# A change to a kernel

A Trainium2 kernel in raw Bass. Each change is traced through the code before it is run; then its result is given, and at the end why.

## The inputs

The reference program's inputs, by name, type and shape:

~~~text
x: float32 [4, 1024, 256]
ctx_1024: float32 [4, 77, 256]
L0_ffn_gate_w: float32 [16, 256]
L0_ffn_gate_b: float32 [16]
L0_ffn_We1: float32 [16, 256, 128]
L0_ffn_be1: float32 [16, 128]
L0_ffn_We2: float32 [16, 128, 256]
L0_ffn_be2: float32 [16, 256]
L0_ffn_We3: float32 [16, 256, 128]
L0_ffn_be3: float32 [16, 128]
L0_ffn_ws1: float32 [256, 256]
L0_ffn_bs1: float32 [256]
L0_ffn_ws2: float32 [256, 256]
L0_ffn_bs2: float32 [256]
L0_ffn_ws3: float32 [256, 256]
L0_ffn_bs3: float32 [256]
~~~

## The kernel

This version passes the check below. Parts that the changes do not touch are left out, as marked.

~~~python
import concourse.bass as bass
from concourse import mybir
ALU = mybir.AluOpType
ACT = mybir.ActivationFunctionType
AX = mybir.AxisListType
F32 = mybir.dt.float32
BF16 = mybir.dt.bfloat16
I32 = mybir.dt.int32
P = 128
QUAD = 32
B, S, D = 4, 1024, 256
CTX = 77
KC = D // P
CH = S // QUAD
W = CH + 1
CUT = 16
PARTS = ((0, CUT), (CUT, 40), (40, CTX))
NT = CTX + QUAD - 1
MASK_CUTS = (72, 36, 12, 0)
MASK_HALF = 36
TILES = B * S // P
TOK = B * S
E = 16
G = 4
I = 128
MS = 2
SLOT_TILES = (2 * TOK + E * (P - 1)) // P
SPARE_TILES = 16
RG = TOK + P
ROW = D + 2
WD = D + 2
XW = D + E
DUMP = 2 * TOK
BIG = 1e30
TINY = 1.2e-38
EPS = 1e-5
ROUND = 1.5 * 2.0 ** 23
GT = 8
EARLY = 6
CONSTS = 9
def build(nc, x, ctx, gate_w, gate_b, we1, be1, we2, be2, we3, be3, ws1, bs1, ws2, bs2, ws3, bs3, out):
    def sb(name, shape, dt=F32):
        return nc.alloc_sbuf_tensor(name, shape, dt)
    def ps(name, shape, dt=F32):
        return nc.alloc_psum_tensor(name, shape, dt)
    def sem(name):
        return nc.alloc_semaphore(name)
    cost_skew = nc.dram_tensor("cost_skew", (P, NT * W), F32, kind="Internal").ap()
    mask_skew = nc.dram_tensor("mask_skew", (P, NT * CH), BF16, kind="Internal").ap()
    slot_rows = nc.dram_tensor("slot_rows", (E * RG + SPARE_TILES * P, ROW), F32, kind="Internal").ap()
    results = nc.dram_tensor("results", (DUMP, D), F32, kind="Internal").ap()
    top = [(nc.sbuf_base + 63) // 64 * 64]
    def size(shape, dt):
        n = 2 if dt is BF16 else 4
        for k in shape[1:]:
            n *= k
        return (n + 31) // 32 * 32
    def place(name, shape, dt=F32, at=None):
        cursor = top if at is None else at
        off = cursor[0]
        cursor[0] = off + size(shape, dt)
        assert cursor[0] <= nc.sbuf_usable_end, (name, cursor[0])
        return nc.alloc_sbuf_tensor_at(name, shape, dt, offset=off)
    ident = place("ident", [P, P])
    identb = place("identb", [P, P], BF16)
    ones = place("ones", [P, QUAD])
    stats = place("stats", [P, CH, 6])
    sm = place("sm", [P, 10, CH])
# ... lines 69 to 77 left out
    w2 = place("w2", [P, E, WD])
    sw1 = place("sw1", [P, KC, MS * I])
    sw3 = place("sw3", [P, KC, MS * I])
    sw2 = place("sw2", [P, MS, D])
    sb1 = place("sb1", [P, MS])
    sb3 = place("sb3", [P, MS])
    gwT = place("gwT", [P, KC, E])
    gb = place("gb", [P, E])
    fill = place("fill", [P, ROW])
    before = place("before", [P, P], BF16)
    onesb = place("onesb", [P, P], BF16)
    base_e = place("base_e", [P, E], BF16)
    ids = place("ids", [P, TILES])
# ... lines 91 to 98 left out
    bs2_rows = place("bs2_rows", [P, D], BF16)
# ... lines 100 to 102 left out
    R = place("R", [P, NT + 1, W])
    m_at = top[0]
    M = place("M", [P, NT, W])
# ... lines 106 to 108 left out
    F = place("F", [P, NT, W])
    v_at = top[0]
    V = place("V", [P, NT + 1, W], BF16)
# ... lines 112 to 114 left out
    A = place("A", [P, NT + 1, W], BF16)
# ... lines 116 to 163 left out
    stage = place("stage", [P, TILES, ROW], at=cursor)
# ... lines 165 to 167 left out
    silu = place("silu", [P, 2, MS, 512], at=cursor)
# ... lines 169 to 176 left out
    psT = [[ps(f"psT{h}{c}", [P, 4, P]) for c in range(KC)] for h in range(2)]
# ... lines 178 to 192 left out
    psZ = [[psT[1][j][:, :, :].rearrange("p a b -> p (a b)") for j in range(2)], [psC[j][:, :] for j in range(2)]]
    def z_bank(g, j):
        return psZ[0 if g < 2 else 1][j]
    w13f = w13[:, :, :, :].rearrange("p c e i -> p (c e i)")
    w2f = w2[:, :, :].rearrange("p e d -> p (e d)")
    b2f = b2[:, :, :].rearrange("p e d -> p (e d)")
    def live(i, c):
        return not isinstance(i, int) or 0 <= 8 * i + c < SLOT_TILES
    def head(i, c):
        return isinstance(i, int) and 8 * i + c < 0
    def load_expert(eng, regs, i, c):
        eng.reg_load(regs[c % 4], etab[0:1, bass.ds(8 * i + c, 1)])
    def expert(eng, regs, c):
        return eng.snap(regs[c % 4], min_val=0, max_val=(E - 1) * WD)
    LOOPS = (SLOT_TILES - 16) // 8
    def pipeline(eng, step):
        for c in range(-1, 15):
            step(0, c)
        with eng.Fori(1, LOOPS + 1) as i:
            for c in range(7, 15):
                step(i, c)
        for c in range(8 * LOOPS + 15, SLOT_TILES + 3):
            step(0, c)
# ... lines 216 to 266 left out
    x2_turned = sem("x2_turned")
    x2T_ready = sem("x2T_ready")
    shifted = sem("shifted")
    expd = sem("expd")
# ... lines 271 to 294 left out
    h_ready = sem("h_ready")
    silu_ready = sem("silu_ready")
    act_ready = sem("act_ready")
    z_ready = sem("z_ready")
    z_used = sem("z_used")
    x_turned = sem("x_turned")
    xT_copied = sem("xT_copied")
    h_done = sem("h_done")
    w_act = sem("w_act")
    w_dve = sem("w_dve")
    silu_done = sem("silu_done")
    gated = sem("gated")
    y_done = sem("y_done")
    y_read = sem("y_read")
    id_copied = sem("id_copied")
    combined = sem("combined")
    etab_ready = sem("etab_ready")
    shared_small = sem("shared_small")
    tail_in = [sem(f"tail_in{i}") for i in range(4)]
    scattered = sem("scattered")
    split_step = sem("split_step")
    xs_loaded = [sem(f"xs_loaded{i}") for i in range(4)]
    res_out = [sem(f"res_out{i}") for i in range(8)]
    zeros_ready = sem("zeros_ready")
    bs2_loaded = sem("bs2_loaded")
    passed = sem("passed")
    xk_dram = x.rearrange("b (c k) d -> (b c) k d", k=CH)
    xn_dram = x.rearrange("b (t p) d -> p (b t) d", p=P)
    results_in = results.rearrange("(p t w) d -> p t w d", t=TILES, w=2)
    out_nat = out.rearrange("b (t p) d -> p (b t) d", p=P)
    with nc.Block() as block:
        @block.sync
        def _(sp):
# ... lines 328 to 332 left out
            for n in range(0, NT, 16):
                k = min(16, NT - n)
                sp.dma_start(cost_skew[:, n * W:(n + k) * W], zeros[:, 0:k * W]).then_inc(pads_zeroed, 16)
            sp.wait_ge(pads_zeroed, 16 * ((NT + 15) // 16))
            for part, (lo, hi) in enumerate(PARTS):
                sp.wait_ge(cost_ready[part], 1)
                for b in range(B):
                    dst = bass.AP(tensor=cost_skew.tensor, offset=(b * QUAD * NT + lo) * W,
                                  ap=[[(NT + 1) * W, QUAD], [1, (hi - lo) * W]])
                    sp.dma_start(dst, cost[QUAD * b:QUAD * b + QUAD, lo:hi, :].rearrange("p i w -> p (i w)")
                                 ).then_inc(cost_out, 16)
                sp.wait_ge(cost_out, 16 * B * (part + 1))
# ... lines 345 to 358 left out
            sp.dma_start(sw3[:, :, :], ws3.rearrange("(c p) i -> p c i", p=P)).then_inc(shared_small, 16)
            sp.dma_start(sw2[:, :, :], ws2.rearrange("(c p) d -> p c d", p=P)).then_inc(shared_small, 16)
            with nc.allow_non_contiguous_dma(reason="two columns of biases"):
                sp.dma_start(sb1[:, :], bs1.rearrange("(m p) -> p m", p=P)).then_inc(shared_small, 16)
                sp.dma_start(sb3[:, :], bs3.rearrange("(m p) -> p m", p=P)).then_inc(shared_small, 16)
            sp.dma_start(gb[:, :], gate_b.partition_broadcast(P)).then_inc(shared_small, 16)
            sp.dma_start(bs2b[:, :], bs2.partition_broadcast(P)).then_inc(bs2_loaded, 16)
# ... lines 366 to 372 left out
            def read_rows(lo, hi):
                for b in range(B):
                    src = bass.AP(tensor=mask_skew.tensor, offset=(b * QUAD * NT + lo) * CH,
                                  ap=[[(NT + 1) * CH, QUAD], [1, (hi - lo) * CH]])
                    sp.dma_start(maskU[QUAD * b:QUAD * b + QUAD, lo:hi, :].rearrange("p i w -> p (i w)"),
                                 src).then_inc(mask_in, 16)
            for part, lo in enumerate(MASK_CUTS):
# ... lines 380 to 393 left out
            sp.dma_start(b2[:, :, 0:D], be2.partition_broadcast(P)).then_inc(biases_loaded, 16)
            def load_slots(i, u):
                sp.reg_load(sp_row[u], rowtab[0:1, bass.ds(4 * i + u, 1)])
                at = sp.snap(sp_row[u], min_val=0, max_val=E * RG + (SPARE_TILES - 1) * P)
                sp.dma_start(xs[:, u, :], slot_rows[bass.ds(at, P), :]).then_inc(xs_loaded[u], 16)
            def load_later(i, u):
                sp.wait_ge(x_turned, 4 * i + u - 3)
                sp.wait_ge(id_copied, 4 * i + u - 3)
                load_slots(i, u)
            sp.wait_ge(etab_ready, 1)
            sp.wait_ge(spare_filled, 16 * SPARE_TILES)
            sp.wait_ge(filled, 16 * E)
            sp.wait_ge(scattered, 16 * 2 * TILES)
            for u in range(4):
                load_slots(0, u)
            with sp.Fori(1, SLOT_TILES // 4) as i:
                for u in range(4):
                    load_later(i, u)
            for u in range(SLOT_TILES % 4):
                load_later(SLOT_TILES // 4, u)
            for u in range(8):
                sp.wait_ge(res_out[u], 16 * len(range(u, SLOT_TILES, 8)))
            def load_results(g):
                sp.dma_start(back[:, g % 4, :, :, :], results_in[:, 4 * g:4 * g + 4, :, :]).then_inc(tail_in[g % 4], 16)
            for g in range(4):
# ... lines 419 to 426 left out
        def _(pool):
# ... lines 428 to 433 left out
            pool.affine_select(out=ident[:, :], in_=ident[:, :], compare_op=ALU.not_equal, fill=1.0, base=0,
                               pattern=[[-1, P]], channel_multiplier=1).then_inc(const_ready, 1)
            pool.memset(bs2_rows[:, :], 0.0).then_inc(bs2_zeroed, 1)
            pool.memset(onesb[:, :], 1.0).then_inc(pool_step, 1)
            pool.memset(before[:, :], 1.0).then_inc(pool_step, 1)
            pool.memset(low_e[:, :, :], TINY).then_inc(pool_step, 1)
# ... lines 440 to 444 left out
            pool.iota(rev_e[:, :], [[-1, E]], base=E, channel_multiplier=0,
                      allow_small_or_imprecise_dtypes=True).then_inc(const_ready, 1)
            pool.iota(first_row[:, :], [[RG, E]], base=0, channel_multiplier=0,
                      allow_small_or_imprecise_dtypes=True).then_inc(const_ready, 1)
            for n, (lo, each) in enumerate(((0, TOK // (P // 2)), (P // 2, P // (P // 2)))):
                pool.wait_ge(const_ready, 6 + n)
                pool.iota(base_e[lo:lo + P // 2, :], [[each, E]], base=0, channel_multiplier=0,
                          allow_small_or_imprecise_dtypes=True).then_inc(const_ready, 1)
            pool.wait_ge(const_ready, 8)
            pool.iota(ids[:, :], [[2, TILES]], base=0, channel_multiplier=2 * TILES,
                      allow_small_or_imprecise_dtypes=True).then_inc(const_ready, 1)
            pool.memset(fill[:, 0:D], 0.0).then_inc(fill_ready, 1)
            pool.iota(fill[:, D:ROW], [[1, 2]], base=DUMP, channel_multiplier=1,
                      allow_small_or_imprecise_dtypes=True).then_inc(fill_ready, 1)
            pool.wait_ge(ctx_loaded, 16)
            pool.tensor_copy(ctx_rest[:, :, :], ctx_sb[:, :, :])
# ... lines 461 to 481 left out
                if part == 0:
                    ins.then_inc(split_step, 1)
            ins.then_inc(parts_ready, 2)
            pool.wait_ge(mask_turned, 4)
            pool.iota(tile_no[:, :], [[1, SLOT_TILES]], base=0, channel_multiplier=0,
                      allow_small_or_imprecise_dtypes=True).then_inc(tables_ready, 1)
            pool.wait_ge(tables_ready, 1)
            pool.iota(tile_row[:, :], [[P, SLOT_TILES]], base=0, channel_multiplier=1,
                      allow_small_or_imprecise_dtypes=True).then_inc(tables_ready, 1)
            for T in range(TILES):
                pool.wait_ge(routed, T // GT + 1)
                pool.wait_ge(staged, T + 1)
                for w in range(2):
                    pool.indirect_dma_start(
                        out=slot_rows, out_offset=bass.IndirectOffsetOnAxis(ap=slot[:, w, T:T + 1], axis=0),
                        in_=stage[:, T, :], in_offset=None).then_inc(scattered, 16)
            def send(i, u):
                pool.wait_ge(y_read, 8 * i + u + 1)
                pool.sem_inc(passed, 1)
                pool.indirect_dma_start(
                    out=results, out_offset=bass.IndirectOffsetOnAxis(ap=idx[:, u:u + 1], axis=0),
                    in_=ys[:, u, :], in_offset=None, bounds_check=DUMP - 1,
                    oob_is_err=False).then_inc(res_out[u], 16)
            with pool.Fori(0, SLOT_TILES // 8) as i:
                for u in range(8):
                    send(i, u)
            for u in range(SLOT_TILES % 8):
                send(SLOT_TILES // 8, u)
        @block.scalar
        def _(act):
# ... lines 512 to 520 left out
            def copy_turned(n):
                act.wait_ge(turned, n + 1)
                if n >= 2:
                    act.wait_ge(dist_ready, n - 1)
                for c in range(KC):
                    ins = act.activation(xT[:, n % 2, c, :, :], psT[n % 2][c][:, :, :], ACT.Copy)
                ins.then_inc(xT_act, 1)
            def inverse_std(h):
                s = slice(CH // 2 * h, CH // 2 * (h + 1))
                act.wait_ge(var_ready, h + 1)
                act.activation(sm[:, 3, s], sm[:, 2, s], ACT.Ln).then_inc(log_ready, 1)
                act.wait_ge(log_ready, h + 1)
                act.activation(sm[:, 1, s], sm[:, 3, s], ACT.Exp, scale=-0.5).then_inc(std_ready, 1)
            def scaled(n):
                act.wait_ge(dist_ready, n + 1)
                act.wait_ge(norm_ready, n // 4 + 1)
                for k in range(4 * n, 4 * n + 4):
                    ins = act.activation(cost[:, :, 1 + k], psD[n % 2][:, k % 4, 0:CTX], ACT.Identity,
                                         scale=sm[:, 1, k:k + 1], bias=sm[:, 9, k:k + 1])
                ins.then_inc(dist_act, 1)
# ... lines 541 to 593 left out
            act.wait_ge(const_ready, CONSTS)
            act.activation(stage[:, :, D:D + 1], ids[:, :].unsqueeze(2), ACT.Copy).then_inc(ids_staged, 1)
            def turned2(n):
                act.wait_ge(x2_turned, n + 1)
                lo = n % 2 * 2 * P
                act.activation(x2T[:, n // 2, :, lo:lo + 2 * P],
                               psD[0][:, :, :].rearrange("p (c u) t -> p c (u t)", c=KC),
                               ACT.Copy).then_inc(x2T_ready, 1)
            def stage_tile(T):
                act.activation(stage[:, T, 0:D], xk[:, T, 0:D], ACT.Identity, scale=sm[:, 1, T:T + 1],
                               bias=sm[:, 4, T:T + 1]).then_inc(staged, 1)
            def exponentials(g):
                act.wait_ge(shifted, g + 1)
                act.activation(orig[:, GT * g:GT * g + GT, :], t1[:, :, :], ACT.Exp).then_inc(expd, 1)
            def shared_silu_half(g, m):
                act.wait_ge(h_ready, 2 * g + m + 1)
                if g >= 2:
                    act.wait_ge(z_ready, 2 * (g - 1))
                act.activation(silu[:, g % 2, m, :], psT[m][0][:, :, :].rearrange("p a b -> p (a b)"), ACT.Silu,
                               bias=sb1[:, m:m + 1]).then_inc(silu_ready, 1)
            act.wait_ge(shared_small, 96)
            for g in range(TILES // GT):
# ... lines 616 to 662 left out
        def _(pe):
# ... lines 664 to 686 left out
            def warm_up(n):
                for _ in range(n):
                    pe.matmul(psT[1][1][:, :, :].rearrange("p a b -> p (a b)"), onesb[:, :],
                              onesb[:, :].unsqueeze(1).to_broadcast([P, 4, P]), start=True, stop=True)
            def turn(n):
                h = n % 2
                pe.wait_ge(x_loaded[n // 2], 16)
                if n >= 2:
                    pe.wait_ge(xT_act, n - 1)
                for c in range(KC):
                    for k in range(4):
                        mm = pe.transpose(psT[h][c][:, k, :], xc[:, 4 * n + k, c * P:(c + 1) * P], ident[:, :])
                mm.then_inc(turned, 1)
# ... lines 700 to 730 left out
            def turn_nat(n):
                if n >= 2:
                    pe.wait_ge(nat_copied, n - 1)
                for c in range(KC):
                    for k in range(4):
                        mm = pe.transpose(psT[n % 2][c][:, k, :], xk[:, 4 * n + k, c * P:(c + 1) * P], ident[:, :])
                mm.then_inc(nat_turned, 1)
            def gate(n):
                pe.wait_ge(nat_copied, n + 1)
                for k in range(4):
                    for c in range(KC):
                        mm = pe.matmul(psL[:, 4 * n + k, :], xT[:, n % 2, c, k, :], gwT[:, c, :],
                                       start=(c == 0), stop=(c == KC - 1))
                mm.then_inc(x_gated, 1)
# ... lines 745 to 756 left out
            pe.wait_ge(bs2_step, 1)
            pe.matmul(psB, ident[:, :], bs2b[:, :], start=True, stop=False)
            pe.matmul(psB, minus[:, :], bs2_part[:, 0, :], start=False, stop=True).then_inc(bs2_left, 1)
            pe.wait_ge(bs2_step, 2)
            pe.matmul(psB, ident[:, :], bs2b[:, :], start=True, stop=False)
            pe.matmul(psB, minus[:, :], bs2_part[:, 0, :], start=False, stop=False)
            pe.matmul(psB, minus[:, :], bs2_part[:, 1, :], start=False, stop=True).then_inc(bs2_left, 1)
            pe.wait_ge(const_ready, CONSTS)
            pe.wait_ge(nat_copied, 8)
# ... lines 766 to 768 left out
            for q in range(4):
                dst = psT[q // 2][q % 2][0:CTX, :, :].rearrange("p a b -> p (a b)").bitcast(BF16)
                for k in range(8):
                    mm = pe.transpose(dst[:, k * P:(k + 1) * P], maskU[:, :, 8 * q + k], identb[:, :])
                mm.then_inc(mask_turned, 1)
            def gather(T):
                if T % GT == 0:
                    pe.wait_ge(maskT_ready, T // GT + 1)
                    pe.wait_ge(maskT_act, T // GT + 1)
                if T >= 2:
                    pe.wait_ge(x2_ready, T - 1)
                b, j = T // 8, T % 8
                lhs = maskT[:, 32 * b + 4 * j:32 * b + 4 * j + 4, :].rearrange("i p k -> i (p k)")
                for part in range(3):
                    mm = pe.matmul(psC[T % 2][:, 0:XW], lhs, ctx_parts[:, part, b, :], start=(part == 0), stop=(part == 2))
                mm.then_inc(gathered, 1)
            def turn2(n):
                pe.wait_ge(staged, 2 * n + 2)
                if n:
                    pe.wait_ge(x2T_ready, n)
                else:
                    pe.wait_ge(x_gate_ready, 1)
                for u in range(2):
                    for c in range(KC):
                        mm = pe.transpose(psD[0][:, 2 * c + u, :], stage[:, 2 * n + u, c * P:(c + 1) * P], ident[:, :])
                mm.then_inc(x2_turned, 1)
            def ranks(g):
                pe.wait_ge(oh_ready, g + 1)
                out_ = psR[:, GT * g:GT * g + GT, :]
                pe.matmul(out_, before[:, :], ohb[:, GT * g:GT * g + GT, :], start=True, stop=False)
                pe.matmul(out_, onesb[:, :], base_e[:, :].unsqueeze(1).to_broadcast([P, GT, E]), start=False, stop=False)
                if g:
                    pe.matmul(out_, onesb[:, :], prevb[:, g, :].unsqueeze(1).to_broadcast([P, GT, E]),
                              start=False, stop=False)
                for t in range(GT - 1):
                    later = GT - 1 - t
                    mm = pe.matmul(psR[:, GT * g + t + 1:GT * g + GT, :], onesb[:, :],
                                   ohb[:, GT * g + t, :].unsqueeze(1).to_broadcast([P, later, E]),
                                   start=False, stop=(t == GT - 2))
                mm.then_inc(ranked, 1)
            def shared_h(g, m):
                if g == 0:
                    pe.wait_ge(maskT_ready, B)
                    pe.wait_ge(maskT_act, B)
                elif m == 0 or g > 2:
                    pe.wait_ge(act_ready, 2 * g - 1 + m)
                else:
                    pe.wait_ge(z_used, 2 * g)
                for w, ps_ in ((sw1, psT[m][0]), (sw3, psT[m][1])):
                    for c in range(KC):
                        mm = pe.matmul(ps_[:, :, :].rearrange("p a b -> p (a b)"), w[:, c, m * P:(m + 1) * P],
                                       x2T[:, g, c, :], start=(c == 0), stop=(c == KC - 1))
                mm.then_inc(h_ready, 1)
            def shared_z(g):
                pe.wait_ge(act_ready, 2 * g + 2)
                for j in range(2):
                    if g == 2:
                        pe.wait_ge(x2_ready, TILES)
                        pe.wait_ge(fill_rows_ready, 2)
                    elif g > 2:
                        pe.wait_ge(z_used, 2 * (g - 1) + j + 1)
                    for u in range(2):
                        z = z_bank(g, j)[:, u * D:(u + 1) * D]
                        pe.matmul(z, onesb[0:3 * QUAD, :], bs2_rows[0:3 * QUAD, :], start=True, stop=False)
                        for m in range(MS):
                            mm = pe.matmul(z, silu[:, g % 2, m, (2 * j + u) * P:(2 * j + u + 1) * P], sw2[:, m, :],
                                           start=False, stop=(m == MS - 1))
                    mm.then_inc(z_ready, 1)
            pe.wait_ge(parts_ready, 3)
            pe.wait_ge(shared_small, 96)
            pe.wait_ge(bs2_split, 1)
            for T in range(GT + 5):
                gather(T)
            warm_up(6)
            for n in range(4):
                turn2(n)
            ranks(0)
            for T in range(GT + 5, 2 * GT):
                gather(T)
            for g in range(1, TILES // GT):
                n = GT * (g + 1)
                more = n < TILES
                if more:
                    gather(n)
                    gather(n + 1)
                if g >= 2:
                    shared_z(g - 2)
                pe.wait_ge(x2T_ready, 2 * g)
                shared_h(g - 1, 0)
                if more:
                    gather(n + 2)
                    gather(n + 3)
                turn2(4 * g)
                turn2(4 * g + 1)
                shared_h(g - 1, 1)
                turn2(4 * g + 2)
                turn2(4 * g + 3)
                ranks(g)
                if more:
                    for T in range(n + 4, n + GT):
                        gather(T)
            pe.wait_ge(totals_ready, 1)
            pe.wait_ge(x2_ready, TILES)
            pe.matmul(psN, onesb[:, :], prevb[:, TILES // GT, :], start=True, stop=True).then_inc(counted, 1)
            pe.wait_ge(x2T_ready, TILES // 2)
            for g in range(TILES // GT - 1, EARLY):
                shared_h(g, 0)
                shared_z(g - 1)
                shared_h(g, 1)
            shared_z(EARLY - 1)
            pe_expert = [pe.alloc_register(f"pe_expert{u}") for u in range(4)]
            def pe_step_of(i, c):
                q = 8 * i + c
                if live(i, c + 1):
                    r = c + 1
                    pe.wait_ge(xs_loaded[r % 4], 16 * (2 * i + r // 4 + 1))
                    if not head(i, r - 2):
# ... lines 886 to 902 left out
                if live(i, c - 1):
                    e = expert(pe, pe_expert, c - 1)
                    pe.wait_ge(gated, q)
                    if not head(i, c - 3):
                        pe.wait_ge(y_read, q - 2)
                    pe.matmul(psY[(c - 1) % 2], hgT[:, (c - 1) % 2, :], w2f[:, bass.ds(e, D)],
                              start=True, stop=True).then_inc(y_done, 1)
            pe.wait_ge(etab_ready, 1)
            pe.wait_ge(expert_weights_loaded, 112)
            pe.wait_ge(z_used, 2 * EARLY)
            pipeline(pe, pe_step_of)
            pe.wait_ge(y_read, SLOT_TILES)
            for g in range(EARLY, 8):
                for m in range(MS):
                    shared_h(g, m)
                shared_z(g)
        @block.vector
        def _(dve):
            done = [0]
            def link(ins):
                done[0] += 1
                ins.then_inc(dve_step, 1)
                dve.wait_ge(dve_step, done[0])
            def start(ins):
                done[0] += 1
                ins.then_inc(dve_step, 1)
            def settle():
                dve.wait_ge(dve_step, done[0])
            def variance(s, ready):
                me, m2e, mo, m2o = (stats[:, s, i] for i in (1, 2, 4, 5))
                dve.tensor_tensor(sm[:, 6, s], m2e, m2o, ALU.add)
                link(dve.tensor_tensor(sm[:, 5, s], me, mo, ALU.subtract))
                link(dve.tensor_tensor(sm[:, 5, s], sm[:, 5, s], sm[:, 5, s], ALU.mult))
                link(dve.scalar_tensor_tensor(out=sm[:, 6, s], in0=sm[:, 5, s], scalar=D / 4.0, in1=sm[:, 6, s],
                                              op0=ALU.mult, op1=ALU.add))
                dve.tensor_scalar(sm[:, 2, s], sm[:, 6, s], 1.0 / D, EPS, ALU.mult, ALU.add).then_inc(ready, 1)
            def minus_mean(s):
                link(dve.tensor_tensor(sm[:, 7, s], stats[:, s, 1], stats[:, s, 4], ALU.add))
                dve.tensor_scalar(sm[:, 0, s], sm[:, 7, s], -0.5, None, ALU.mult)
            def half(h):
                return slice(CH // 2 * h, CH // 2 * (h + 1))
            def statistics(g):
                dve.wait_ge(x_loaded[g], 16)
                for k in range(8 * g, 8 * g + 8):
                    ins = dve.bn_stats(stats[:, k, :], xc[:, k, :])
                start(ins)
            def inverse_root(s):
                v, r, t = sm[:, 2, s], sm[:, 1, s], sm[:, 8, s]
                link(dve.tensor_tensor(t, r, r, ALU.mult))
                link(dve.tensor_tensor(t, t, v, ALU.mult))
                link(dve.tensor_scalar(t, t, -0.5, 1.5, ALU.mult, ALU.add))
                link(dve.tensor_tensor(r, r, t, ALU.mult))
            def norms(h):
                s = half(h)
                r, t = sm[:, 1, s], sm[:, 8, s]
                dve.wait_ge(std_ready, h + 1)
                inverse_root(s)
                link(dve.tensor_tensor(t, r, r, ALU.mult))
                dve.tensor_tensor(sm[:, 9, s], sm[:, 6, s], t, ALU.mult).then_inc(norm_ready, 1)
            def squared(n):
                dve.wait_ge(dist_ready, n + 1)
                dve.wait_ge(norm_ready, n // 4 + 1)
                for k in range(4 * n, 4 * n + 4):
                    ins = dve.tensor_scalar(cost[:, :, 1 + k], psD[n % 2][:, k % 4, 0:CTX], sm[:, 1, k:k + 1],
                                            sm[:, 9, k:k + 1], ALU.mult, ALU.add)
                ins.then_inc(dist_dve, 1)
            dve.wait_ge(const_ready, 2)
            dve.tensor_copy(identb[:, :], ident[:, :]).then_inc(parts_ready, 1)
            dve.tensor_reduce(first_chunk[:, :], ident[:, 0:P:QUAD], AX.X, ALU.add)
            link(dve.tensor_reduce(last_chunk[:, :], ident[:, QUAD - 1:P:QUAD], AX.X, ALU.add))
            link(dve.memset(cost[:, :, 0:1], BIG))
            link(dve.tensor_scalar(cost[:, :, 0:1], cost[:, :, 0:1], first_chunk[:, :], None, ALU.mult))
            link(dve.memset(cost[:, 0, 0:1], 0.0))
            dve.memset(R[:, 0, :], BIG)
# ... lines 977 to 998 left out
            def clip(part):
                lo, hi = PARTS[part]
                c = cost[:, lo:hi, 1:W]
                ins = dve.tensor_tensor(c, c, aa_row[:, lo:hi].unsqueeze(2).to_broadcast([P, hi - lo, CH]), ALU.add)
                if part == 0:
                    link(ins)
                    ins = dve.tensor_scalar(c, c, 0.0, None, ALU.max)
                ins.then_inc(clipped, 1)
            def refine(part):
                lo, hi = PARTS[part]
                c, r, d, i = (m[:, lo:hi, 1:W] for m in (cost, root, rest, inv))
                if part == 0:
                    dve.wait_ge(clipped, 1)
                dve.wait_ge(inverted, part + 1)
                link(dve.tensor_tensor(r, c, i, ALU.mult))
                link(dve.scalar_tensor_tensor(out=d, in0=r, scalar=-0.5, in1=i, op0=ALU.mult, op1=ALU.mult))
                dve.scalar_tensor_tensor(out=c, in0=d, scalar=1.5, in1=r, op0=ALU.add,
                                         op1=ALU.mult).then_inc(cost_ready[part], 1)
# ... lines 1017 to 1029 left out
            def left_wins(t):
                dve.tensor_tensor(M[:, t, 1:W], R[:, t + 1, 0:CH], M[:, t, 1:W], ALU.is_lt)
            right = [QUAD - 1] + list(range(QUAD - 1))
            for t in range(NT):
                for part, (lo, _) in enumerate(PARTS):
                    if t == lo:
                        dve.wait_ge(cost_in[part], 16)
                start(dve.tensor_tensor(M[:, t, 1:W], R[:, t, 0:CH], R[:, t, 1:W], ALU.min))
                dve.tensor_tensor(F[:, t, 1:W], R[:, t, 0:CH], R[:, t, 1:W], ALU.is_le)
                settle()
                start(dve.tensor_tensor_scan(R[:, t + 1, :], M[:, t, :], cst[:, t, :], BIG,
                                             ALU.min, ALU.add))
                if t:
                    left_wins(t - 1)
# ... lines 1044 to 1049 left out
            link(dve.memset(cst[:, :, CH:W], 1.0))
            dve.tensor_scalar(cst[:, :, CH:W], cst[:, :, CH:W], last_chunk[:, :], None, ALU.mult)
            def flags(t):
                return dve.scalar_tensor_tensor(out=cst[:, t, 0:CH], in0=F[:, t, 1:W], scalar=0.5, in1=M[:, t, 1:W],
                                                op0=ALU.mult, op1=ALU.max)
            left = list(range(1, QUAD)) + [0]
            link(flags(NT - 1))
            def rev(tns, t):
                return bass.AP(tensor=tns, offset=t * W + CH, ap=[[tns.shape[1] * W, P], [-1, W]])
            def path(t):
                return dve.scalar_tensor_tensor(out=mask[:, t, :], in0=V[:, t, 1:W], scalar=1.0,
                                                in1=A[:, t + 1, 0:CH], op0=ALU.is_ge, op1=ALU.subtract)
# ... lines 1062 to 1077 left out
            for b in range(B):
                for q in (0, 2):
                    src = psT[q // 2][q % 2][0:CTX, :, :].rearrange("p a b -> p (a b)").bitcast(BF16)
                    src = src.rearrange("i (k p) -> i p k", k=8)
                    ins = dve.tensor_copy(maskT[:, QUAD * b:QUAD * b + QUAD, 8 * q:8 * q + 8],
                                          src[:, QUAD * b:QUAD * b + QUAD, :])
                ins.then_inc(maskT_ready, 1)
            def x2_stats(T):
                dve.wait_ge(x2_ready, T + 1)
                return dve.bn_stats(stats[:, T, :], xk[:, T, 0:D])
            def take(*Ts):
                for T in Ts:
                    if T >= TILES:
                        continue
                    dve.wait_ge(gathered, T + 1)
                    dve.tensor_tensor(xk[:, T, :], psC[T % 2][:, 0:XW], xk[:, T, :], ALU.add).then_inc(x2_ready, 1)
                    if T % GT:
                        x2_stats(T - 1)
            def shared_act(g):
                for m in range(MS):
                    dve.wait_ge(silu_ready, 2 * g + m + 1)
                    dve.scalar_tensor_tensor(out=silu[:, g % 2, m, :],
                                             in0=psT[m][1][:, :, :].rearrange("p a b -> p (a b)"),
                                             scalar=sb3[:, m:m + 1], in1=silu[:, g % 2, m, :],
                                             op0=ALU.add, op1=ALU.mult).then_inc(act_ready, 1)
            def shared_add(g):
                for j in range(2):
                    n = 2 * g + j
                    dve.wait_ge(z_ready, n + 1)
                    pair = xk[:, 2 * n:2 * n + 2, 0:D]
                    dve.tensor_tensor(pair, z_bank(g, j).rearrange("p (t d) -> p t d", t=2), pair,
                                      ALU.add).then_inc(z_used, 1)
            def over_e(ap):
                return ap.unsqueeze(2).to_broadcast([P, GT, E])
            def line(a):
                return a[:, :, :].rearrange("p t e -> p (t e)")
            def select(g):
                s = slice(GT * g, GT * g + GT)
                po = orig[:, s, :]
                HE = GT * E
# ... lines 1118 to 1124 left out
                dve.tensor_tensor(hi, pr[:, :, 0], pr[:, :, 1], ALU.max)
                link(dve.tensor_tensor(lo, pr[:, :, 0], pr[:, :, 1], ALU.min))
                hi2, lo2 = (a.rearrange("p (g two) -> p g two", two=2) for a in (hi, lo))
                gsf, gkf, gpf = (line(a) for a in (gs, gk, gp))
                dve.tensor_tensor(gsf, hi2[:, :, 0], hi2[:, :, 1], ALU.max)
                dve.tensor_tensor(gkf, hi2[:, :, 0], hi2[:, :, 1], ALU.min)
                link(dve.tensor_tensor(gpf, lo2[:, :, 0], lo2[:, :, 1], ALU.max))
                link(dve.tensor_tensor(gkf, gkf, gpf, ALU.max))
# ... lines 1133 to 1166 left out
            def weigh(g):
                s = slice(GT * g, GT * g + GT)
                link(dve.tensor_tensor(prod_w[:, :, :, :], orig[:, s, :].unsqueeze(1).to_broadcast([P, 2, GT, E]),
                                       oh[:, :, s, :], ALU.mult))
                return dve.tensor_reduce(wt[:, :, s], prod_w[:, :, :, :], AX.X, ALU.add)
            def place_rows(g):
                s = slice(GT * g, GT * g + GT)
                two = [P, 2, GT, E]
                dve.wait_ge(ranked, g + 1)
                link(dve.tensor_tensor(prod_s[:, :, :, :], psR[:, s, :].unsqueeze(1).to_broadcast(two), oh[:, :, s, :],
                                       ALU.mult))
                link(dve.tensor_reduce(slotf[:, :, :], prod_s[:, :, :, :], AX.X, ALU.add))
                if g == 0:
                    dve.wait_ge(ids_staged, 1)
                dve.tensor_copy(stage[:, s, D + 1:ROW], slotf[:, 0, :].unsqueeze(2))
                dve.tensor_copy(slot[:, :, s], slotf[:, :, :]).then_inc(routed, 1)
            dve.wait_ge(shared_small, 96)
            dve.wait_ge(const_ready, CONSTS)
            dve.wait_ge(x_nat, 64)
            dve.wait_ge(x_gate_ready, 1)
            take(*range(GT))
            for g in range(TILES // GT):
                s = slice(GT * g, GT * g + GT)
# ... lines 1190 to 1192 left out
                minus_mean(s)
                take(n, n + 1)
                dve.wait_ge(std2_ready, g + 1)
                inverse_root(s)
# ... lines 1197 to 1199 left out
                link(dve.tensor_reduce(r1[:, :], t1[:, :, :], AX.X, ALU.max))
                dve.tensor_tensor(t1[:, :, :], t1[:, :, :], over_e(r1[:, :]), ALU.subtract).then_inc(shifted, 1)
                take(n + 2)
                select(g)
                count(g)
                if g:
                    weigh(g - 1)
                if g == 0:
                    take(n + 3)
                if g >= 2:
                    shared_add(g - 2)
                place_rows(g)
                if g:
                    take(n + 3)
                    shared_act(g - 1)
                take(*range(n + 4, n + GT))
            dve.wait_ge(counted, 1)
            dve.tensor_tensor(fill_row[:, :], psN, first_row[:, :], ALU.add).then_inc(fill_rows_ready, 1)
            start(dve.tensor_scalar(te[:, :], psN, (P - 1) / 2.0, 1.0 / P, ALU.add, ALU.mult))
            settle()
            dve.memset(one_e[:, :], 1.0).then_inc(fill_rows_ready, 1)
            link(dve.tensor_scalar(te[:, :], te[:, :], ROUND, None, ALU.add))
            link(dve.tensor_scalar(te[:, :], te[:, :], -ROUND, None, ALU.add))
            dve.tensor_scalar(jump[:, :], te[:, :], -float(P), float(RG), ALU.mult, ALU.add)
            link(dve.tensor_tensor_scan(tend[:, :], one_e[:, :], te[:, :], 0.0, ALU.mult, ALU.add))
            link(weigh(TILES // GT - 1))
            shared_add(TILES // GT - 2)
            sq = [P, SLOT_TILES, E]
            dve.wait_ge(tables_ready, 2)
            link(dve.tensor_tensor(passed_e[:, :, :], tend[:, :].unsqueeze(1).to_broadcast(sq),
                                   tile_no[:, :].unsqueeze(2).to_broadcast(sq), ALU.is_le))
            start(dve.tensor_tensor(jumps[:, :, :], passed_e[:, :, :], jump[:, :].unsqueeze(1).to_broadcast(sq), ALU.mult))
            shared_act(TILES // GT - 1)
            link(dve.tensor_reduce(tmp[:, 0:SLOT_TILES], passed_e[:, :, :], AX.X, ALU.add))
            dve.tensor_scalar(etab[:, :], tmp[:, 0:SLOT_TILES], float(E - 1), float(WD), ALU.min, ALU.mult)
            link(dve.tensor_reduce(rowf[:, :], jumps[:, :, :], AX.X, ALU.add))
            link(dve.tensor_tensor(rowf[:, :], rowf[:, :], tile_row[:, :], ALU.add))
            dve.tensor_copy(rowtab[:, :], rowf[:, :]).then_inc(etab_ready, 1)
            shared_add(TILES // GT - 1)
            for g in range(TILES // GT, EARLY):
                shared_act(g)
                shared_add(g)
            dve_expert = [dve.alloc_register(f"dve_expert{u}") for u in range(4)]
            def dve_step_of(i, c):
                q = 8 * i + c
                if live(i, c - 2):
                    r = c - 2
                    e = expert(dve, dve_expert, r)
                    dve.wait_ge(y_done, q - 1)
                    if not head(i, r - 8):
                        dve.wait_ge(res_out[r % 8], 16 * (i + r // 8))
                    dve.tensor_tensor(ys[:, r % 8, :], psY[r % 2], b2f[:, bass.ds(e, D)],
                                      ALU.add).then_inc(y_read, 1)
                if live(i, c + 1):
                    load_expert(dve, dve_expert, i, c + 1)
                    e = expert(dve, dve_expert, c + 1)
                    if not head(i, c - 1):
                        dve.wait_ge(h_done, q)
                    dve.tensor_copy(w_now[:, (c + 1) % 2, 0, :], w13f[:, bass.ds(e, 2 * I)]).then_inc(w_dve, 1)
                if live(i, c):
                    e = expert(dve, dve_expert, c)
                    dve.wait_ge(xs_loaded[c % 4], 16 * (2 * i + c // 4 + 1))
                    if not head(i, c - 8):
                        dve.wait_ge(res_out[c % 8], 16 * (i + c // 8))
                    dve.scalar_tensor_tensor(out=idx[:, c % 8:c % 8 + 1], in0=xs[:, c % 4, D + 1:ROW],
                                             scalar=rowf[:, bass.ds(q, 1)], in1=xs[:, c % 4, D:D + 1],
                                             op0=ALU.not_equal, op1=ALU.add).then_inc(id_copied, 1)
                    dve.wait_ge(silu_done, q + 1)
                    if not head(i, c - 2):
                        dve.wait_ge(y_done, q - 1)
                    dve.scalar_tensor_tensor(out=hgT[:, c % 2, :], in0=psH[c % 2][:, P:2 * P],
                                             scalar=w13f[:, bass.ds(e + D + 1, 1)], in1=sg[:, c % 2, :],
                                             op0=ALU.add, op1=ALU.mult).then_inc(gated, 1)
            dve.wait_ge(biases_loaded, 16)
            dve.wait_ge(expert_weights_loaded, 112)
            pipeline(dve, dve_step_of)
            def combine(g):
                dve.wait_ge(tail_in[g % 4], 16 * (g // 4 + 1))
                for w in range(2):
                    for T in range(4 * g, 4 * g + 4):
                        ins = dve.scalar_tensor_tensor(out=xk[:, T, 0:D], in0=back[:, g % 4, T % 4, w, :],
                                                       scalar=wt[:, w, T:T + 1], in1=xk[:, T, 0:D],
                                                       op0=ALU.mult, op1=ALU.add)
                    if w == 0:
                        link(ins)
                ins.then_inc(combined, 1)
            for g in range(EARLY, 8):
                shared_act(g)
                combine(g - EARLY)
                shared_add(g)
            for g in range(8 - EARLY, 8):
                combine(g)
def kernel(**inputs):
    import numpy as _np
    import concourse.bacc as _bacc
    from concourse import mybir as _mybir
    from concourse.bass_utils import run_bass_kernel_spmd as _run
    nc = _bacc.Bacc("TRN2", target_bir_lowering=False, num_devices=1)
    arrays, args = {}, []
    names = ["x", "ctx_1024"] + ["L0_ffn_" + n for n in (
        "gate_w gate_b We1 be1 We2 be2 We3 be3 ws1 bs1 ws2 bs2 ws3 bs3").split()]
    for name in names:
        a = _np.ascontiguousarray(inputs[name])
        arrays[f"in_{name}"] = a
        args.append(nc.dram_tensor(f"in_{name}", a.shape, _mybir.dt.from_np(a.dtype), kind="ExternalInput").ap())
    out = nc.dram_tensor("out_0", (4, 1024, 256), _mybir.dt.float32, kind="ExternalOutput").ap()
    build(nc, *args, out)
    r = _run(nc, [arrays], core_ids=[0])
    return r.results[0]["out_0"]
~~~

## The check

Each version is built for the chip and then run in the instruction-level simulator with its race detector on. The run must end, and the outputs must be finite and agree with the reference within bounds. A version can fail by a data race, a semaphore race, a deadlock, NaN or inf, wrong values, a read of memory that it has not written, or a refusal by the build. The simulator fills memory that was never written with NaN and refuses most reads of bytes that still belong to an earlier tile. The race detector takes semaphore waits and drains, with what follows from them, as order. Queue order serves between TensorE's matmuls and transposes, except in the row-tile case below; on another engine it does not order a compute instruction's write after an earlier compute instruction's read, whatever the distance. It also counts as data races, when nothing orders them, two engines on one PSUM bank and 32-partition quadrant, reads included; two matmuls from different row tiles of one tiling mode into one bank and quadrant; and two Pool instructions in which different Q7 cores both read or both write the same 16 partitions, the cores being counted from each operand's start partition. A wait on an engine's compute instruction covers its earlier compute instructions. Most reads of SBUF or PSUM bytes last written under another tensor's name are refused, padding included.

## Change 1, to the kernel above

~~~diff
--- before.py
+++ after.py
@@ -36,7 +36,7 @@
 EPS = 1e-5
 ROUND = 1.5 * 2.0 ** 23
 GT = 8
-EARLY = 6
+EARLY = 5
 CONSTS = 9
 def build(nc, x, ctx, gate_w, gate_b, we1, be1, we2, be2, we3, be3, ws1, bs1, ws2, bs2, ws3, bs3, out):
     def sb(name, shape, dt=F32):
@@ -491,6 +491,8 @@
             for T in range(TILES):
                 pool.wait_ge(routed, T // GT + 1)
                 pool.wait_ge(staged, T + 1)
+                if T and T % 4 == 0:
+                    pool.wait_ge(scattered, 16 * 2 * T)
                 for w in range(2):
                     pool.indirect_dma_start(
                         out=slot_rows, out_offset=bass.IndirectOffsetOnAxis(ap=slot[:, w, T:T + 1], axis=0),
@@ -814,26 +816,32 @@
                     pe.wait_ge(act_ready, 2 * g - 1 + m)
                 else:
                     pe.wait_ge(z_used, 2 * g)
+                pe.wait_ge(x2T_ready, min(2 * g + 2, TILES // 2))
                 for w, ps_ in ((sw1, psT[m][0]), (sw3, psT[m][1])):
                     for c in range(KC):
                         mm = pe.matmul(ps_[:, :, :].rearrange("p a b -> p (a b)"), w[:, c, m * P:(m + 1) * P],
                                        x2T[:, g, c, :], start=(c == 0), stop=(c == KC - 1))
                 mm.then_inc(h_ready, 1)
-            def shared_z(g):
-                pe.wait_ge(act_ready, 2 * g + 2)
-                for j in range(2):
+            def shared_z_tile(g, j, u):
+                if j == u == 0:
+                    pe.wait_ge(act_ready, 2 * g + 2)
+                if u == 0:
                     if g == 2:
                         pe.wait_ge(x2_ready, TILES)
                         pe.wait_ge(fill_rows_ready, 2)
                     elif g > 2:
                         pe.wait_ge(z_used, 2 * (g - 1) + j + 1)
+                z = z_bank(g, j)[:, u * D:(u + 1) * D]
+                pe.matmul(z, onesb[0:3 * QUAD, :], bs2_rows[0:3 * QUAD, :], start=True, stop=False)
+                for m in range(MS):
+                    mm = pe.matmul(z, silu[:, g % 2, m, (2 * j + u) * P:(2 * j + u + 1) * P], sw2[:, m, :],
+                                   start=False, stop=(m == MS - 1))
+                if u:
+                    mm.then_inc(z_ready, 1)
+            def shared_z(g):
+                for j in range(2):
                     for u in range(2):
-                        z = z_bank(g, j)[:, u * D:(u + 1) * D]
-                        pe.matmul(z, onesb[0:3 * QUAD, :], bs2_rows[0:3 * QUAD, :], start=True, stop=False)
-                        for m in range(MS):
-                            mm = pe.matmul(z, silu[:, g % 2, m, (2 * j + u) * P:(2 * j + u + 1) * P], sw2[:, m, :],
-                                           start=False, stop=(m == MS - 1))
-                    mm.then_inc(z_ready, 1)
+                        shared_z_tile(g, j, u)
             pe.wait_ge(parts_ready, 3)
             pe.wait_ge(shared_small, 96)
             pe.wait_ge(bs2_split, 1)
@@ -843,33 +851,30 @@
             for n in range(4):
                 turn2(n)
             ranks(0)
-            for T in range(GT + 5, 2 * GT):
+            for T in range(GT + 5, 2 * GT + 2):
                 gather(T)
             for g in range(1, TILES // GT):
                 n = GT * (g + 1)
                 more = n < TILES
                 if more:
-                    gather(n)
-                    gather(n + 1)
-                if g >= 2:
-                    shared_z(g - 2)
-                pe.wait_ge(x2T_ready, 2 * g)
-                shared_h(g - 1, 0)
-                if more:
                     gather(n + 2)
                     gather(n + 3)
-                turn2(4 * g)
-                turn2(4 * g + 1)
-                shared_h(g - 1, 1)
-                turn2(4 * g + 2)
-                turn2(4 * g + 3)
+                for pair in range(GT // 2):
+                    if g >= 2:
+                        shared_z_tile(g - 2, pair // 2, pair % 2)
+                    turn2(GT // 2 * g + pair)
+                    if pair == 1 and more:
+                        gather(n + 4)
+                shared_h(g - 1, 0)
                 ranks(g)
                 if more:
-                    for T in range(n + 4, n + GT):
+                    shared_h(g - 1, 1)
+                    for T in range(n + 5, min(n + GT + 2, TILES)):
                         gather(T)
             pe.wait_ge(totals_ready, 1)
             pe.wait_ge(x2_ready, TILES)
             pe.matmul(psN, onesb[:, :], prevb[:, TILES // GT, :], start=True, stop=True).then_inc(counted, 1)
+            shared_h(TILES // GT - 2, 1)
             pe.wait_ge(x2T_ready, TILES // 2)
             for g in range(TILES // GT - 1, EARLY):
                 shared_h(g, 0)
@@ -913,9 +918,11 @@
             pipeline(pe, pe_step_of)
             pe.wait_ge(y_read, SLOT_TILES)
             for g in range(EARLY, 8):
-                for m in range(MS):
-                    shared_h(g, m)
-                shared_z(g)
+                shared_h(g, 0)
+                if g > EARLY:
+                    shared_z(g - 1)
+                shared_h(g, 1)
+            shared_z(7)
         @block.vector
         def _(dve):
             done = [0]
@@ -1093,13 +1100,15 @@
                     dve.tensor_tensor(xk[:, T, :], psC[T % 2][:, 0:XW], xk[:, T, :], ALU.add).then_inc(x2_ready, 1)
                     if T % GT:
                         x2_stats(T - 1)
+            def shared_act_half(g, m):
+                dve.wait_ge(silu_ready, 2 * g + m + 1)
+                dve.scalar_tensor_tensor(out=silu[:, g % 2, m, :],
+                                         in0=psT[m][1][:, :, :].rearrange("p a b -> p (a b)"),
+                                         scalar=sb3[:, m:m + 1], in1=silu[:, g % 2, m, :],
+                                         op0=ALU.add, op1=ALU.mult).then_inc(act_ready, 1)
             def shared_act(g):
                 for m in range(MS):
-                    dve.wait_ge(silu_ready, 2 * g + m + 1)
-                    dve.scalar_tensor_tensor(out=silu[:, g % 2, m, :],
-                                             in0=psT[m][1][:, :, :].rearrange("p a b -> p (a b)"),
-                                             scalar=sb3[:, m:m + 1], in1=silu[:, g % 2, m, :],
-                                             op0=ALU.add, op1=ALU.mult).then_inc(act_ready, 1)
+                    shared_act_half(g, m)
             def shared_add(g):
                 for j in range(2):
                     n = 2 * g + j
@@ -1209,10 +1218,14 @@
                 if g >= 2:
                     shared_add(g - 2)
                 place_rows(g)
-                if g:
-                    take(n + 3)
-                    shared_act(g - 1)
-                take(*range(n + 4, n + GT))
+                if g == 0:
+                    take(*range(n + 4, n + GT))
+                elif n < TILES:
+                    take(n + 3, n + 4)
+                    shared_act_half(g - 1, 0)
+                    take(n + 5, n + 6)
+                    shared_act_half(g - 1, 1)
+                    take(n + 7)
             dve.wait_ge(counted, 1)
             dve.tensor_tensor(fill_row[:, :], psN, first_row[:, :], ALU.add).then_inc(fill_rows_ready, 1)
             start(dve.tensor_scalar(te[:, :], psN, (P - 1) / 2.0, 1.0 / P, ALU.add, ALU.mult))
@@ -1222,23 +1235,27 @@
             link(dve.tensor_scalar(te[:, :], te[:, :], -ROUND, None, ALU.add))
             dve.tensor_scalar(jump[:, :], te[:, :], -float(P), float(RG), ALU.mult, ALU.add)
             link(dve.tensor_tensor_scan(tend[:, :], one_e[:, :], te[:, :], 0.0, ALU.mult, ALU.add))
+            shared_act_half(TILES // GT - 2, 0)
             link(weigh(TILES // GT - 1))
-            shared_add(TILES // GT - 2)
             sq = [P, SLOT_TILES, E]
             dve.wait_ge(tables_ready, 2)
             link(dve.tensor_tensor(passed_e[:, :, :], tend[:, :].unsqueeze(1).to_broadcast(sq),
                                    tile_no[:, :].unsqueeze(2).to_broadcast(sq), ALU.is_le))
+            shared_act_half(TILES // GT - 2, 1)
             start(dve.tensor_tensor(jumps[:, :, :], passed_e[:, :, :], jump[:, :].unsqueeze(1).to_broadcast(sq), ALU.mult))
-            shared_act(TILES // GT - 1)
+            shared_act_half(TILES // GT - 1, 0)
             link(dve.tensor_reduce(tmp[:, 0:SLOT_TILES], passed_e[:, :, :], AX.X, ALU.add))
+            shared_add(TILES // GT - 2)
             dve.tensor_scalar(etab[:, :], tmp[:, 0:SLOT_TILES], float(E - 1), float(WD), ALU.min, ALU.mult)
+            shared_act_half(TILES // GT - 1, 1)
             link(dve.tensor_reduce(rowf[:, :], jumps[:, :, :], AX.X, ALU.add))
             link(dve.tensor_tensor(rowf[:, :], rowf[:, :], tile_row[:, :], ALU.add))
             dve.tensor_copy(rowtab[:, :], rowf[:, :]).then_inc(etab_ready, 1)
-            shared_add(TILES // GT - 1)
             for g in range(TILES // GT, EARLY):
-                shared_act(g)
-                shared_add(g)
+                shared_act_half(g, 0)
+                shared_add(g - 1)
+                shared_act_half(g, 1)
+            shared_add(EARLY - 1)
             dve_expert = [dve.alloc_register(f"dve_expert{u}") for u in range(4)]
             def dve_step_of(i, c):
                 q = 8 * i + c
@@ -1283,12 +1300,22 @@
                     if w == 0:
                         link(ins)
                 ins.then_inc(combined, 1)
-            for g in range(EARLY, 8):
-                shared_act(g)
-                combine(g - EARLY)
-                shared_add(g)
-            for g in range(8 - EARLY, 8):
-                combine(g)
+            shared_act(5)
+            combine(0)
+            combine(1)
+            shared_act_half(6, 0)
+            shared_add(5)
+            combine(2)
+            shared_act_half(6, 1)
+            combine(3)
+            shared_act_half(7, 0)
+            combine(4)
+            shared_add(6)
+            shared_act_half(7, 1)
+            combine(5)
+            combine(6)
+            shared_add(7)
+            combine(7)
 def kernel(**inputs):
     import numpy as _np
     import concourse.bacc as _bacc
~~~

### Trace

1. The hunks, in order.
   - `EARLY` goes from 6 to 5. This moves group 5 of the shared expert behind the expert pipeline.
   - Pool scatter: adds `wait_ge(scattered, 16 * 2 * T)` at every fourth T.
   - `shared_h` gains a wait on `x2T_ready`. `shared_z` is split into `shared_z_tile(g, j, u)` over banks psT[1][j] or psC[j].
   - PE loop over g: gathers run two further ahead, z tiles alternate with turn2 (psD[0]), and shared_h halves move behind turn2 and ranks. `shared_h(2, 1)` goes after psN.
   - PE tail: h(g,0), z(g-1), h(g,1), then z(7).
   - DVE: `shared_act_half` is new. Takes, act halves and adds are reordered in the loop, in the table section and in the early section.
   - DVE tail: the two loops become an explicit list of act halves, combines and adds on silu, psT, z banks and xk.

2. Scatter wait. At T=4 eight scatters are issued, 128 in total, and the wait asks for 128. At T=28 it asks for 896 = 56 × 16, again everything issued. Since only the full sum meets it, no partial completion can pass. SP's `16 * 2 * TILES` = 1024 is unchanged. Closed.

3. Gathers against takes. Before the loop PE reaches gather(17), which needs x2_ready 16. DVE reaches take(15) after place_rows(0), whose `ranked` 1 comes from ranks(0), issued before gather(13).
   - g=1: gather(18), (19), (20) need 17, 18, 19. take(16), take(17) and take(18) all come before select(1), so they do not need ranks(1).
   - After ranks(1), gather(21..25) need 20..24. DVE gives take(19,20), act half (0,0), take(21,22), half (0,1), take(23). Half (0,1) needs shared_h(0,1), which PE issues before gather(21).
   - g=2: gather(26..28) need up to 27, given by take(26), n+2. gather(29..31) follow.
   - No cycle between PE and DVE.

4. Does `shared_h` overwrite a live bank? h(1,0) waits act_ready 1, so psT[0] has been read by half (0,0). h(1,1) waits z_used 2: shared_add(0) has read psT[1], and z(0) itself waited for act_ready 2. h(2,0) waits 3 and h(2,1) waits z_used 4, given by shared_add(1) at g=3. h(3,m) waits 5 and 6. Each covers the previous reader of its bank.

5. z tiles. u=1 opens with `start=True` in the same bank as u=0. It clears bits only, the u=0 sum is already finished, and z_ready comes only at u=1. The transposes between them go to psD[0] and gather(20) or gather(28) to psC. z(0) and z(1) need act_ready 2 and 4, given by the DVE halves at the end of g=1 and g=2. z(2) on psC keeps its waits on x2_ready 32 and fill_rows_ready 2.

6. Could ScalarE's order conflict with the new PE order? PE now needs all four turned2 of a group before h(g-1,0), and exponentials(g) before h(g-1,1). The body of the ScalarE loop is left out, and so are act_step_of, pe_step_of, centre, count and select. This remains a possible stop that the printed lines do not show.

7. Table and early section on DVE. Half (2,0) needs h(2,0), issued in the loop. Half (2,1) needs h(2,1), after psN, which needs nothing later from DVE. Half (3,0) needs h(3,0) with act_ready 5. shared_add(2) needs z(2) with act_ready 6. Half (3,1) follows. g=4: h(4,0) needs 7, z(3) needs 8 and z_used 5, 6, h(4,1) needs 8, z(4) needs 10. At the end z_used is 10 = 2·EARLY, as PE waits before the pipeline. The inserted operations separate no producer from its link: tmp is linked before etab, and jumps is covered by the link on tmp's reduce.

8. Tail counts. h(5,m) needs act_ready 9, 10. h(6,0) needs 11, z(5) 12 with z_used 9, 10. h(6,1) needs 12, h(7,0) 13, z(6) 14 with z_used 11, 12. h(7,1) needs 14, z(7) 16 with z_used 13, 14. DVE supplies act 5, 6.0, add 5, 6.1, 7.0, add 6, 7.1, add 7 in a fitting order. silu(7,m) waits z_ready 12, from z(5), before h(7,0). No deadlock here.

9. Does each `combine(g)` find xk settled after `shared_add(g)`? Both read and write tiles 4g to 4g+3. combine holds one `link` after its w=0 pass, which waits for DVE and so covers all earlier DVE work.
   - add(5) writes tiles 20..23; combine(2), (3), (4) link before combine(5). Covered.
   - add(6) writes 24..27; combine(5) links before combine(6). Covered.
   - add(7) writes 28..31 and combine(7) is the very next call. Its first operations are `in1=xk[:, T, 0:D]` for T=28..31, and its own link comes only after they are issued.

10. Can something else order add(7) before those reads? The only wait between is `dve.wait_ge(tail_in[g % 4], 16 * (g // 4 + 1))`, that is tail_in[3] ≥ 32. It is met by the load of results group 7 into back slot 3. Slot 3 is freed by combine(3), earlier than add(7); part of that SP loop is left out, but nothing printed ties it to z_used 15 or 16. shared_add's second wait, z_ready 16, comes from PE's z(7), which waited only for z_used 14. add(7)'s own increment goes to z_used, which DVE never waits on. In the old tail add(7) was followed by combine(2), whose link covered it long before combine(7).

11. Is queue order enough on VectorE? The Trainium skill's VectorE page says the drain between operations does not make a same-engine read after write safe, and that a semaphore is needed; it also records that one intervening operation removed the stale reads measured. Here tile 28 has one operation between, add's j=1 half. The check, however, counts only waits and drains as order outside TensorE. The kernel's own `wait_ge(x2_ready, T + 1)` in x2_stats and the link inside combine, at a distance of four operations, follow the same rule. The pair is unordered on every schedule, with a write after a write on the same tiles.

12. Weighing. Unordered xk tiles 28 to 31 between shared_add(7) and combine(7) are certain from the printed lines. A stop in ScalarE's unseen order would come earlier but is only possible. Values would probably be right in time order, so the race detector is what is expected to object.

Verdict before the run: it fails with a data race (chance of passing: 14 in 100).

### Result

The version failed with a data race.

~~~text
RaceCondition: Single-core race (core 0)
READ(xk_58) without proper synchronization with prior op WRITE(xk_58) which is DVE instruction #1872, but this READ is only synchronized with DVE instructions through #1867.
Prior Instruction I-7324 : DVE TensorTensor wait:S[z_ready]>=15 out=[dt.float32@xk_58_set+7616:[[8704, 128], [272, 2], [1, 256]]] in=[dt.float32@psC0_set:[[512, 128], [1, 512]], dt.float32@xk_58_set+7616:[[8704, 128], [272, 2], [1, 256]]] op=AluOpType.add  update:S[z_used]++1
Current Instruction I-7328 : DVE TensorScalarPtr wait:S[tail_in3]>=32 out=[dt.float32@xk_58_set+7616:[[8704, 128], [1, 256]]] in=[dt.float32@back_145_set+6144:[[8192, 128], [1, 256]], dt.float32@wt_75_set+28:[[64, 128], [1, 1]], dt.float32@xk_58_set+7616:[[8704, 128], [1, 256]]] op0=AluOpType.mult reverse0=False op1=AluOpType.add reverse1=False apply_transpose=False is_tensor_scalar_addr=False is_scalar_tensor_tensor=True is_tensor_tensor_scan=False negate_second_output=False 
  F
~~~

## Trying a fix

Steps 9 and 10 found it: the DVE write #1872, waiting z_ready>=15, is `shared_add(7)` on tile 28 (7616/272); the read, waiting tail_in3>=32, is in `combine(7)`; #1867 is `combine(6)`'s linked instruction. A repair needs a DVE wait or an explicit drain between them; moving the add before `combine(6)` supplies the wait.

~~~diff
--- before.py
+++ after.py
@@ -1314,6 +1314,6 @@
             shared_act_half(7, 1)
             combine(5)
+            shared_add(7)
             combine(6)
-            shared_add(7)
             combine(7)
 def kernel(**inputs):
~~~

The link in `combine(6)` now follows both writes of `shared_add(7)`, so its wait orders tiles 28 to 31 before `combine(7)`. `shared_add(6)` stays covered by the link in `combine(5)`. z(7) needs act_ready 16 and z_used 14, both supplied earlier, so the move closes no cycle. All counts and the order of `combined` stay. What remains is a hidden fault after the stopping point, such as in the left-out SP lines. Chance of passing: 91 in 100.

The patched version passed the check.

The run confirms that the swap closes the reported race and shows no fault behind it in the simulator; the patched version was not run on a chip. The patch cures: the existing link now covers both adds of group 7. It gives up one overlap: `combine(6)` now queues behind the wait for z(7). The rest of the change stays. The reported write #1872 starts at tile 28 and covers tiles 28 and 29; the second add of group 7, on tiles 30 and 31, was unordered before `combine(7)` in the same way.

## Why change 1 failed

The deciding rule comes from the check: VectorE queue order does not order a read after a write, so a wait or a drain must cover the add. Before the change, the link in `combine(2)` stood after `shared_add(7)` and protected `combine(7)`.

For a chip, the Trainium skill's VectorE page reports stale same-engine reads without a semaphore, removed in its measurements by one intervening operation. Here one stands between, so harm is unclear.

The trace in hindsight. The forecast was right, and steps 9 and 10 decided it. Step 10 has one false phrase: z(7) "waited only for z_used 14". `shared_z_tile(7, 0, 0)` also waits for `act_ready` 16. That count comes from `shared_act_half(7, 1)`, issued before `combine(5)` and so before the adds of group 7, and the finding stands.
Step 6 overstates one need: before h(g-1,0) PE waits for only three of the group's four `turned2` copies, since `turn2(4g+3)` asks for `x2T_ready` 4g+3 and `shared_h(g-1, 0)` for only 2g. Step 5 names gather(20), but no z tile is issued at g=1; only gather(28) stands among z tiles. Neither slip touches the finding.
Step 6 left a doubt over left-out ScalarE lines. The patched version keeps the PE order, and the VectorE order but for one swap in the tail, and it ran to its end, which settles that doubt for the simulator.

To carry over. When calls on an engine other than TensorE are reordered, check for each read or write of a buffer that a wait or drain covering the engine's earlier conflicting accesses still stands between them; a link inside a neighbouring call may have been the only one.
